# A change to a kernel

A Trainium2 kernel in raw Bass. Each change is traced through the code before it is run; then its result is given, and at the end why.

## The kernel

This version passes the check below. Parts that the changes do not touch are left out, as marked.

~~~python
from contextlib import ExitStack
import numpy as np
import concourse.bass as bass
from concourse import mybir
P = 128
F32 = mybir.dt.float32
BF16 = mybir.dt.bfloat16
U32 = mybir.dt.uint32
ALU = mybir.AluOpType
ACT = mybir.ActivationFunctionType
AX = mybir.AxisListType.X
BATCH, SEQ, DIM = 8, 256, 128
TOKENS = BATCH * SEQ
TILES = TOKENS // P
DEPTH, STATE, CONV, RANK = 4, 16, 4, 8
INNER = 2 * DIM
HALVES = INNER // P
BANK = 512
# ... lines 19 to 23 left out
CH_TILES = 4
CH = CH_TILES * P
CHUNKS = TILES // CH_TILES
# ... lines 27 to 30 left out
HEADS, HD = 16, 8
STRIPS = 4
HGROUPS = HEADS // STRIPS
STRIP = P // STRIPS
# ... lines 35 to 40 left out
class Steps:
    def __init__(self, sem, names):
        self.sem, self.names = sem, names.split()
        self.n = len(self.names)
        assert len(set(self.names)) == self.n
# ... lines 46 to 49 left out
def need(eng, sem, value):
    if not isinstance(value, int) or value > 0:
        eng.wait_ge(sem, value)
class Core:
    def __init__(self, nc, ctx):
        self.nc, self.ctx = nc, ctx
        self.resid = self.sb("resid", [P, TILES, DIM])
        self.normed = self.sb("normed", [P, TILES, DIM])
        self.ident = self.sb("ident", [P, P])
        self.stats = self.sb("stats", [P, TILES, 6])
        self.meanvar = self.sb("meanvar", [P, TILES, 2])
        self.lnvar = self.sb("lnvar", [P, TILES])
        self.rstd = self.sb("rstd", [P, TILES])
        self.eps = self.sb("eps", [P, 1])
        self.one = self.sb("one", [P, 1])
        self.wgT = self.sb("wgT", [P, FTILES * P])
        self.wuT = self.sb("wuT", [P, FTILES * P])
        self.wdT = self.sb("wdT", [P, FTILES, DIM])
        self.ring = ctx.enter_context(nc.psum_tensor("ring", [P, 4 * BANK], F32))
        self.acc = ctx.enter_context(nc.psum_tensor("acc", [P, 4 * BANK], F32))
    def sb(self, name, shape, dt=F32, ctx=None):
        return (ctx or self.ctx).enter_context(self.nc.sbuf_tensor(name, shape, dt))
    def sem(self, name):
        return self.ctx.enter_context(self.nc.semaphore(name))
    def steps(self, name, names):
        return Steps(self.sem(name), names)
class LayerNorm:
    def __init__(self, core, tag):
        self.core = core
        self.dve = core.steps(f"{tag}_norm_vector", "stats moments normed")
        self.act = core.steps(f"{tag}_norm_scalar", "log rstd")
# ... lines 81 to 95 left out
    def scalar(self, a):
        nc, c = self.core.nc, self.core
        self.dve.wait(a, "moments")
        nc.scalar.activation(c.lnvar[:, :], c.meanvar[:, :, 1], ACT.Ln, bias=c.eps[:, :]).then_inc(self.act.sem, 1)
# ... lines 100 to 105 left out
SG = 4
NSUB = NPAIR * SUBS
HALF = P // 2
CHAN = CONV + 3 + STATE
CB, DTB, DSKIP, ALOG = CONV, CONV + 1, CONV + 2, CONV + 3
XP_COLS = 64
C_ROW, B_ROW = 16, 32
DECAYS, HIDS = 4, 3
class Ring:
    def __init__(self, core, banks):
        self.banks = banks
        self.s_full = core.sem("ring_bank_filled")
        self.s_act, self.s_dve = core.sem("ring_bank_read_by_scalar"), core.sem("ring_bank_read_by_vector")
        self.order, self.nth, self.reader = [], {}, {}
        for n in range(-1, NPAIR + 1):
            self.plan(n)
        counts = {True: 0, False: 0}
        for use in self.order:
            counts[self.by_vector(use)] += 1
            self.reader[use] = counts[self.by_vector(use)]
    def plan(self, n):
        def use(kind, m):
            if 0 <= m < NPAIR:
                self.nth[kind, m] = len(self.order)
                self.order.append((kind, m))
# ... lines 131 to 139 left out
    def bank(self, kind, n):
        at = self.nth[kind, n] % 2
        return self.banks[:, at * BANK:(at + 1) * BANK]
    def wait_free(self, t, kind, n):
        at = self.nth[kind, n] - 2
        if at >= 0:
            self.wait_read(t, *self.order[at])
    def wait_filled(self, eng, kind, n):
        eng.wait_ge(self.s_full, self.nth[kind, n] + 1)
    def wait_read(self, eng, kind, n):
        use = (kind, n)
        eng.wait_ge(self.s_dve if self.by_vector(use) else self.s_act, self.reader[use])
def mamba_stage(core, x, w_xi, w_z, w_xp, w_dt, w_out, chan, ident_in, c_rows, diag_rows):
# ... lines 153 to 155 left out
    with ExitStack() as stage:
        def sb(name, shape, dt=F32):
            return core.sb(name, shape, dt, stage)
# ... lines 159 to 206 left out
        def tiles(p):
# ... lines 208 to 227 left out
        with nc.Block(no_gpsimd_drain=True) as block:
            @block.sync
            def _(sp):
                def weights(la):
                    b = la % 2
                    sp.dma_start(wxi[:, b, :], w_xi[la]).then_inc(s_wxi, 16)
                    sp.dma_start(ch[:, b, :, :], chan[la]).then_inc(s_chan, 16)
                    sp.dma_start(wx[:, b, :, :], w_xp[la]).then_inc(s_w, 16)
                    for e in range(2):
                        sp.dma_start(wd[e * HALF:e * HALF + RANK, b, :], w_dt[la]).then_inc(s_w, 16)
                    sp.dma_start(wz[:, b, :], w_z[la]).then_inc(s_w, 16)
                    sp.dma_start(wo[:, b, :, :], w_out[la]).then_inc(s_w, 32)
                def c_store(n):
                    ring.wait_read(sp, "xp", n)
                    for e in range(2):
                        at = e * HALF + C_ROW
                        for q in range(2):
                            dst = c_rows[n % 2, :, e, :].rearrange("s (j q r) -> s q j r", j=2, q=2)[:, q]
                            sp.dma_start(dst, in_time(bc[at:at + STATE, n % 2, :])[:, :, q]).then_inc(s_scr, 16)
                    sp.wait_ge(s_scr, 64 * (n + 1))
                def c_spread(n, g):
                    if n:
                        sp.wait_ge(s_prod, (n - 1) * SUBS + 4 * g + 4)
                    rows = c_rows[n % 2, g * SG:(g + 1) * SG].rearrange("s e t -> s (e t)")
                    sp.dma_start(c_rep[:, g, :, :], rows.unsqueeze(0).broadcast_to([P, SG, PT])).then_inc(s_crep[g], 16)
                def b_store(n):
                    if n >= NPAIR:
                        return
                    ring.wait_read(sp, "bt1", n)
                    if n >= 2:
                        for half in s_bd:
                            sp.wait_ge(half, SG // 2 * (n - 1) * 16)
                    z = diag_rows[n % 2]
                    (row, _), (block, _), (one, _) = z.ap
                    for j in range(2):
                        dst = bass.AP(z.tensor, z.offset + j * HALF * row, [[row + SG * one, HALF], [block, SG * 4], [one, SG]])
                        sp.dma_start(dst, b_t[j * HALF:(j + 1) * HALF, n % 2, :, :]).then_inc(s_diag_rows, 16)
                def diagonals(G):
# ... lines 266 to 268 left out
                    sp.wait_ge(s_diag_rows, 32 * (n + 1))
                    need(sp, s_inj, 4 * (G - 1))
                    sp.dma_start(b_diag[:, G % 2], diag_rows[n % 2, :, 4 * g:4 * g + 4, :]).then_inc(s_bd[G % 2], 16)
                def zero_rows():
                    sp.wait_ge(s_zero, 1)
                    for i in range(2):
                        sp.dma_start(diag_rows[i], prod[:, 0].rearrange("p h s n -> p (h s n)").rearrange("p (a n) -> p a n", n=HALF * SG)).then_inc(s_rows0, 16)
                sp.dma_start(core.resid[:, tiles(0), :], x_t[:, tiles(0), :]).then_inc(s_x[0], 16)
                sp.dma_start(ident[:, :], ident_in).then_inc(s_const, 16)
                weights(0)
                for p in range(1, PAIRS):
                    sp.dma_start(core.resid[:, tiles(p), :], x_t[:, tiles(p), :]).then_inc(s_x[p], 16)
# ... lines 281 to 283 left out
                sp.wait_ge(s_rows0, 32)
# ... lines 285 to 290 left out
                for n in range(NPAIR):
                    diagonals(4 * n + 2)
                    if n + 1 < NPAIR:
                        c_store(n + 1)
                        c_spread(n + 1, 0)
                        if n % PAIRS == 0 and lay(n) + 1 < DEPTH:
                            if n:
                                ring.wait_filled(sp, "out", n - 1)
# ... lines 299 to 306 left out
            def _(t):
# ... lines 308 to 322 left out
                def conv(n, taps):
# ... lines 324 to 328 left out
                    for k in taps:
                        for i in range(2):
                            rows = slice(i * HALF, (i + 1) * HALF)
# ... lines 332 to 352 left out
                def bt(n):
                    for e in range(2):
                        ring.wait_free(t, f"bt{e}", n)
                        ring.wait_read(t, "xp", n)
                        at = slice(e * HALF + B_ROW, e * HALF + B_ROW + STATE)
# ... lines 358 to 361 left out
                def dt(n):
# ... lines 363 to 365 left out
                    for h in range(HALVES):
                        for e in range(2):
                            at = slice(e * HALF, e * HALF + RANK)
# ... lines 369 to 395 left out
                def inject(K):
# ... lines 397 to 399 left out
                    need(t, s_scan, K - 1)
# ... lines 401 to 404 left out
                    for q in range(2):
                        for j in range(2):
                            rows = slice(j * HALF, (j + 1) * HALF)
                            at = j * BANK + q * HALF * SG
# ... lines 409 to 414 left out
                def skip(n):
                    need(t, s_gated, n)
                    t.wait_ge(s_diag, lay(n) + 1)
                    ring.wait_read(t, "conv1", n)
                    for i in range(2):
                        rows = slice(i * HALF, (i + 1) * HALF)
                        for h in range(HALVES):
                            last = nc.tensor.matmul(y[h * HALF:(h + 1) * HALF, i * BANK:(i + 1) * BANK], diag_d[rows, lay(n) % 2, h, :],
                                                    u[rows, n % 2, h, :], start=True, stop=False, skip_group_check=True)
                    last.then_inc(s_skip, 1)
                def add_states(G, part):
                    if part == 0:
                        t.wait_ge(s_prod, 4 * G + 4)
                    for s in (2 * part, 2 * part + 1):
                        for i in range(2):
                            rows = slice(i * HALF, (i + 1) * HALF)
                            for h in range(HALVES):
                                last = nc.tensor.matmul(y[h * HALF:(h + 1) * HALF, i * BANK:(i + 1) * BANK], ident[rows, rows],
# ... lines 433 to 488 left out
            def _(a):
                def first_norm(p):
                    a.wait_ge(s_mom, p + 1)
                    nc.scalar.activation(core.lnvar[:, tiles(p)], core.meanvar[:, tiles(p), 1], ACT.Ln, bias=core.eps[:, :]).then_inc(s_log0, 1)
                    a.wait_ge(s_log0, p + 1)
                    nc.scalar.activation(core.rstd[:, tiles(p)], core.lnvar[:, tiles(p)], ACT.Exp, scale=-0.5).then_inc(s_rstd, 1)
                def first_copy(p):
                    a.wait_ge(s_turn, p + 1)
                    src = core.acc[:, p * BANK:(p + 1) * BANK].rearrange("p (b t) -> p b t", b=2)
                    nc.scalar.activation(cur[:, seqs(p), :], src, ACT.Copy).then_inc(s_cur0, 1)
# ... lines 499 to 504 left out
                def read_xi(n):
                    for h in range(HALVES):
# ... lines 507 to 510 left out
                        src = ring.bank(kind, n).rearrange("p (b t) -> p b t", b=2)
                        nc.scalar.activation(xpad[:, h, :, CONV - 1:], src, ACT.Copy).then_inc(ring.s_act, 1)
                def silu_u(n):
                    for h in range(HALVES):
                        kind = f"conv{h}"
                        if h == 0:
                            need(a, s_skip, n - 1)
                            need(a, s_du, n - 1)
                        ring.wait_filled(a, kind, n)
                        nc.scalar.activation(u[:, n % 2, h, :], ring.bank(kind, n), ACT.Silu,
                                             bias=ch[:, lay(n) % 2, h, CB:CB + 1]).then_inc(ring.s_act, 1)
# ... lines 522 to 524 left out
                def read_xp(n):
# ... lines 526 to 528 left out
                    src = ring.bank("xp", n)[:, 0:SEQ].rearrange("p (j q r) -> p j q r", j=2, q=2)
                    nc.scalar.activation(in_time(bc[:, n % 2, :]), src, ACT.Copy).then_inc(ring.s_act, 1)
                def read_bt(n):
                    if n >= 2:
                        a.wait_ge(s_diag_rows, 32 * (n - 1))
                    for e in range(2):
                        ring.wait_filled(a, f"bt{e}", n)
                        dst = b_t[:, n % 2].rearrange("p (g a) s -> p g a s", g=SG)[:, :, 2 * e:2 * e + 2, :].rearrange("p g q s -> p q g s")
                        src = ring.bank(f"bt{e}", n)[:, 0:2 * STATE].rearrange("p (q g s) -> p q g s", q=2, s=SG)
                        nc.scalar.activation(dst, src, ACT.Copy).then_inc(ring.s_act, 1)
                def read_dt(n):
                    for e in range(2):
                        kind = f"dt{e}"
                        ring.wait_filled(a, kind, n)
                        for h in range(HALVES):
                            last = nc.scalar.activation(delta[:, n % 2, h, e * SEQ:(e + 1) * SEQ], ring.bank(kind, n)[:, h * SEQ:(h + 1) * SEQ],
                                                        ACT.Identity, bias=ch[:, lay(n) % 2, h, DTB:DTB + 1])
                        last.then_inc(ring.s_act, 1)
                def softplus(n):
# ... lines 548 to 550 left out
                    nc.scalar.activation(soft[:, :, :], soft[:, :, :], ACT.Ln, bias=core.one[:, :]).then_inc(s_log, 1)
                def read_z(n):
                    for i in range(2):
                        kind = f"z{i}"
                        need(a, s_gated, n - 1)
                        ring.wait_filled(a, kind, n)
                        nc.scalar.activation(gate[:, n % 2, i, :], ring.bank(kind, n), ACT.Copy).then_inc(ring.s_act, 1)
                def read_out(n):
                    ring.wait_filled(a, "out", n)
                    src = ring.bank("out", n).rearrange("p (b t) -> p b t", b=2)
                    nc.scalar.activation(cur[:, seqs(n % PAIRS), :], src, ACT.Copy).then_inc(ring.s_act, 1)
                def read_dut(n):
                    for e in range(2):
                        kind = f"dut{e}"
                        need(a, s_inj, (n - 1) * SUBS)
                        ring.wait_filled(a, kind, n)
                        nc.scalar.activation(du_t[:, n % 2, e, :], ring.bank(kind, n), ACT.Copy).then_inc(ring.s_act, 1)
                def decays(K):
# ... lines 569 to 574 left out
                    need(a, s_scan, K - DECAYS + 1)
# ... lines 576 to 632 left out
            def _(v):
# ... lines 634 to 653 left out
                def clamp(n):
                    ring.wait_read(v, "dt1", n)
                    need(v, s_delta, n)
# ... lines 657 to 660 left out
                def scans(K):
                    v.wait_ge(s_inj, K + 1)
                    v.wait_ge(s_dec, K + 1)
                    need(v, s_prod, K - HIDS + 1)
                    rows = inj[:, K % 2, :].rearrange("p (t s) -> p s t", s=SG)
                    for s in range(SG):
                        last = nc.vector.tensor_tensor_scan(hid[:, K % HIDS, s, :], decay[:, K % DECAYS, s, :], rows[:, s, :], 0.0,
                                                            ALU.mult, ALU.add)
# ... lines 669 to 676 left out
                def add_out(n):
                    ring.wait_filled(v, "out", n)
                    at = core.resid[:, tiles(n % PAIRS), :].rearrange("p t d -> p (t d)")
                    nc.vector.tensor_tensor(at, at, ring.bank("out", n), ALU.add).then_inc(ring.s_dve, 1)
# ... lines 681 to 683 left out
                nc.vector.tensor_tensor(ident_pair[:, :], ident[:, 0:HALF], ident[:, HALF:P], ALU.add).then_inc(s_mask, 1)
# ... lines 685 to 708 left out
            def _(p):
# ... lines 710 to 719 left out
                def products(K):
# ... lines 721 to 724 left out
                    if K % 4 == 0:
                        p.wait_ge(s_crep[g], 16 * (n + 1))
                        need(p, s_sum, K // 4 - 1)
                    at = slice(e * SEQ, (e + 1) * SEQ)
# ... lines 729 to 742 left out
class Rounder:
    def __init__(self, core, sb, tag, blocks, depth=2):
        self.core, self.blocks, self.depth = core, blocks, depth
        self.peak = sb(f"{tag}_peak", [P, depth, blocks])
        self.scale = sb(f"{tag}_scale", [P, depth, blocks])
        self.inv = sb(f"{tag}_inv", [P, depth, blocks])
        self.value = sb(f"{tag}_value", [P, depth, blocks * BLK])
        self.step = sb(f"{tag}_step", [P, depth, blocks * BLK])
        self.s_scales = core.steps(f"{core.stage}_{tag}_scales", "max scale inverse below")
        self.s_normal = core.sem(f"{core.stage}_{tag}_normalised")
        self.s_exponent = core.sem(f"{core.stage}_{tag}_exponent")
        self.s_step = core.sem(f"{core.stage}_{tag}_step")
        self.s_round = core.steps(f"{core.stage}_{tag}_rounds", "shifted rounded")
        self.s_dequant = core.sem(f"{core.stage}_{tag}_dequantised")
# ... lines 757 to 760 left out
    def vector_scales(self, v, src, c):
        nc, i, done = self.core.nc, c % self.depth, self.s_scales
        need(v, self.s_dequant, c - self.depth + 1)
        nc.vector.tensor_reduce(self.peak[:, i, :], src, AX, ALU.max, apply_absolute_value=True).then_inc(done.sem, 1)
# ... lines 765 to 770 left out
    def pool_normal(self, p, src, c):
        i = c % self.depth
        self.s_scales.wait(p, "below", c)
        need(p, self.s_dequant, c - self.depth + 1)
        self.core.nc.gpsimd.tensor_tensor(self.blocked(self.value[:, i, :]), src, self.spread(self.inv[:, i, :]),
# ... lines 776 to 783 left out
    def scalar_step(self, a, c):
        i = c % self.depth
        a.wait_ge(self.s_exponent, c + 1)
        self.core.nc.scalar.activation(self.step[:, i, :], self.step[:, i, :], ACT.Relu, bias=self.core.minus_step[:, :],
                                       scale=HALF_STEP).then_inc(self.s_step, 1)
    def vector_round(self, v, c):
# ... lines 790 to 792 left out
        nc.vector.scalar_tensor_tensor(value, step, HALF_STEP, value, ALU.add, ALU.add).then_inc(self.s_round.sem, 1)
# ... lines 794 to 800 left out
class Weights:
    def __init__(self, core, sb, tag, w_ffn):
        self.core, self.w_ffn = core, w_ffn
        self.raw = sb("raw", [P, WCOLS])
        self.deq = sb("deq", [P, WCOLS])
        self.s_raw = core.sem(f"{tag}_weights_loaded")
        self.pe = core.steps(f"{tag}_weights_tensor", "transposed")
        self.act = core.steps(f"{tag}_weights_scalar", "gate up down")
        self.quant = Rounder(core, sb, "w", WCOLS // BLK)
        self.blocks = self.quant.blocked(self.raw[:, :])
    def load(self, sp):
        sp.dma_start(self.raw[:, :], self.w_ffn).then_inc(self.s_raw, 16)
# ... lines 813 to 831 left out
        nc, core, ring, acc = self.core.nc, self.core, self.core.ring, self.core.acc
# ... lines 833 to 838 left out
def ffn_stage(core, tag, w_ffn=None, attention=None):
    nc, ring, acc, ident = core.nc, core.ring, core.acc, core.ident
    core.stage = tag
    with ExitStack() as stage:
        def sb(name, shape, dt=F32):
            return core.sb(f"{tag}_{name}", shape, dt, stage)
        xq = sb("xq", [P, 2, CH])
        xqT = sb("xqT", [P, 2, CH])
# ... lines 847 to 850 left out
        core.minus_step = sb("minus_step", [P, 1])
# ... lines 852 to 856 left out
        qx = Rounder(core, sb, "x", CH // BLK)
        qh = Rounder(core, sb, "h", HCOLS // BLK, 4)
        weights = Weights(core, sb, tag, w_ffn) if w_ffn is not None else None
        def bank(t, n):
            return t[:, n * BANK:(n + 1) * BANK]
# ... lines 862 to 867 left out
        def chunk_blocks(c):
            return normed_blocks[:, c * (CH // BLK):(c + 1) * (CH // BLK), :]
        def tiles(c):
            return slice(c * CH_TILES, (c + 1) * CH_TILES)
        with nc.Block(no_gpsimd_drain=True) as block:
            @block.sync
            def _(sp):
                if weights:
                    weights.load(sp)
                if attention:
                    attention.load(sp)
            @block.vector
            def _(v):
# ... lines 881 to 898 left out
                def hidden(k):
                    need(v, qh.s_normal, k - 1)
# ... lines 901 to 907 left out
                def add(k):
                    v.wait_ge(s_down, k + 1)
                    at = resid_flat[:, k * 2 * P:(k + 1) * 2 * P]
                    nc.vector.tensor_tensor(at, at, down_bank, ALU.add).then_inc(s_add, 1)
# ... lines 912 to 933 left out
                for k in range(HSTEPS + 3):
# ... lines 935 to 946 left out
                    if k >= 4:
                        add(k - 4)
                for k in range(HSTEPS - 1, HSTEPS):
                    add(k)
            @block.gpsimd
            def _(p):
                def x_normal(c):
                    qx.pool_normal(p, chunk_blocks(c), c)
                def x_dequant(c):
                    need(p, s_xT, c - 1)
# ... lines 957 to 959 left out
                def h_dequant(k):
                    need(p, s_hT, k - 1)
# ... lines 962 to 983 left out
            def _(t):
                def turn_x(c):
                    t.wait_ge(qx.s_dequant, c + 1)
                    need(t, s_xTc, c)
# ... lines 988 to 990 left out
                def gate_up(k):
                    c = k // 2
                    t.wait_ge(s_xTc, c + 1)
                    for i in range(2):
                        n = 2 * k + i
                        need(t, s_silu, n - 1)
                        at = xqT[:, c % 2, (n % CH_TILES) * P:(n % CH_TILES + 1) * P]
                        nc.tensor.matmul(gate_bank[i][:, 0:FFN], at, core.wgT[:, 0:FFN], start=True, stop=True)
                        need(t, s_h, n - 1)
                        nc.tensor.matmul(up_bank[i][:, 0:FFN], at, core.wuT[:, 0:FFN], start=True, stop=True).then_inc(s_gu, 1)
                def turn_h(k):
                    t.wait_ge(qh.s_dequant, k + 1)
                    need(t, s_hTc, k)
# ... lines 1004 to 1008 left out
                def down(k):
                    t.wait_ge(s_hTc, k + 1)
                    need(t, s_add, k)
# ... lines 1012 to 1031 left out
            def _(a):
                def rstd(c):
                    a.wait_ge(s_mom, c + 1)
                    nc.scalar.activation(core.lnvar[:, tiles(c)], core.meanvar[:, tiles(c), 1], ACT.Ln, bias=core.eps[:, :]).then_inc(s_log, 1)
                    a.wait_ge(s_log, c + 1)
                    nc.scalar.activation(core.rstd[:, tiles(c)], core.lnvar[:, tiles(c)], ACT.Exp, scale=-0.5).then_inc(s_rstd, 1)
                def copy_x(c):
                    a.wait_ge(s_xT, c + 1)
                    need(a, s_gu, (c - 1) * CH_TILES)
                    nc.scalar.activation(xqT[:, c % 2, :], ring[:, 0:CH], ACT.Copy).then_inc(s_xTc, 1)
                def gate(k):
                    for i in range(2):
                        n = 2 * k + i
                        a.wait_ge(s_gu, n + 1)
                        need(a, s_h, n - 1)
                        nc.scalar.activation(silu[:, i, :], gate_bank[i][:, 0:FFN], ACT.Silu).then_inc(s_silu, 1)
                def copy_h(k):
                    a.wait_ge(s_hT, k + 1)
                    need(a, s_down, k - 1)
# ... lines 1051 to 1080 left out
GROUPS = UNITS // 2
CH_BATCH = CH // SEQ
MAX_ROW = 2 * HD
S_LEAD, PV_LAG, TURN_LAG, OUT_LAG = 3, 3, 4, 12
ITERATIONS = range(-S_LEAD, UNITS + 6)
class Banks:
    def __init__(self, core):
        ring, acc = core.ring, core.acc
        self.space = {"s0": ring[:, 0:2 * BANK], "s1": ring[:, 2 * BANK:4 * BANK], "t0": acc[:, 0:BANK], "t1": acc[:, BANK:2 * BANK],
                      "v": acc[:, 2 * BANK:3 * BANK], "a": acc[:, 3 * BANK:4 * BANK]}
        self.s_full = {n: core.sem(f"att_bank_{n}_filled") for n in self.space}
# ... lines 1092 to 1098 stand in the diff
                        "mix": "a", "x": "a", "q": "a", "k": "a", "ctx": "a"}[kind]
                self.use(name, kind, n)
    def use(self, name, kind, n):
        self.at[kind, n] = (name, self.uses[name])
        self.uses[name] += 1
    def bank(self, kind, n):
        return self.space[self.at[kind, n][0]]
    def wait_free(self, t, kind, n):
        name, nth = self.at[kind, n]
        need(t, self.s_read[name], nth)
    def fill(self, last, kind, n):
        last.then_inc(self.s_full[self.at[kind, n][0]], 1)
    def wait_filled(self, eng, kind, n):
        name, nth = self.at[kind, n]
        eng.wait_ge(self.s_full[name], nth + 1)
    def read(self, last, kind, n):
        last.then_inc(self.s_read[self.at[kind, n][0]], 1)
    def wait_read(self, eng, kind, n):
        name, nth = self.at[kind, n]
        eng.wait_ge(self.s_read[name], nth + 1)
def iteration(u):
    per, at = 2 * GROUPS // CHUNKS, []
# ... lines 1121 to 1124 left out
    piece("t0", u, UNITS)
    piece("t1", u, UNITS)
    if u % 2:
# ... lines 1128 to 1131 left out
        if 0 <= u and u % per == 9:
            piece("v", u // per + 1, CHUNKS)
    else:
        piece("turn", (u - TURN_LAG) // 2, GROUPS)
        if (u - OUT_LAG) % 8 == 0:
            piece("ctx", (u - OUT_LAG) // 8, BATCH)
        for kind, when in (("x", 2), ("q", 6), ("k", 8)):
            if 0 <= u and u % per == when:
# ... lines 1140 to 1160 stand in the diff
        for a in range(2):
            for j in range(STRIPS):
                count = self.pos[a].shape[1]
# ... lines 1164 to 1169 stand in the diff
    nc, ident = core.nc, core.ident
    qk = tiles.qk
    with ExitStack() as stage:
        def sb(name, shape, dt=F32):
            return core.sb(f"att_{name}", shape, dt, stage)
        ident_b = sb("ident_b", [P, P], BF16)
        mask_b = sb("mask_b", [P, 2, P], BF16)
        xT = sb("xT", [P, CH])
        dense = sb("dense", [P, 2, CH])
        vals = sb("v", [P, TILES, HEADS, HD + 1])
        npk = sb("npk", [P, 2, 2, P])
        probs = sb("probs", [P, 3, STRIPS, BANK])
        mixed = sb("mixed", [P, 2, SEQ])
        inv = sb("inv", [P, 2, 2, STRIPS])
        ctx = sb("ctx", [P, 2, 2, DIM])
# ... lines 1185 to 1188 left out
        s_strip = sem("att_strips_loaded")
        s_bias = sem("att_out_bias_added")
        s_causal, s_inv = sem("att_causal"), sem("att_inverse")
        banks = Banks(core)
        per = 2 * GROUPS // CHUNKS
        def chunk(c):
            return slice(c * CH_TILES, (c + 1) * CH_TILES)
        def where(u):
            return u // 8, u // 2 % HGROUPS, [2 * (u % 2), 2 * (u % 2) + 1]
        def strip(j):
            return slice(j * STRIP, j * STRIP + MAX_ROW + 1)
        def score_bank(u):
            return banks.bank("s", u).rearrange("p (h n) -> p h n", h=2)
        def diagonal(ap):
            return ap.rearrange("p h (c n) -> p h c n", n=P)[:, :, 0::2, :]
# ... lines 1204 to 1210 stand in the diff
                            dst = qk[j * STRIP:j * STRIP + HD, a, c].rearrange("p g b n -> p g (b n)")
                            sp.dma_start(dst, dense[j * STRIP:(j + 1) * STRIP, a, :]).then_inc(s_strip, 16)
            @block.tensor
            def _(t):
                def turn_x(c):
                    banks.wait_free(t, "x", c)
                    t.wait_ge(s_norm, c + 1)
                    for i in range(CH_TILES):
                        last = nc.tensor.transpose(banks.bank("x", c)[:, i * P:(i + 1) * P], core.normed[:, c * CH_TILES + i, :], ident[:, :])
                    banks.fill(last, "x", c)
                def project(a, c):
                    kind = "qk"[a]
# ... lines 1223 to 1228 stand in the diff
                    for i in range(CH_TILES):
                        last = nc.tensor.matmul(banks.bank("v", c)[:, i * P:(i + 1) * P], xT[:, i * P:(i + 1) * P], tiles.wqkv[:, 2, :],
                                                start=True, stop=True)
                    banks.fill(last, "v", c)
                def mask_scores(u):
# ... lines 1234 to 1237 left out
                def score(u, i, tile):
                    b, g, js = where(u)
                    q, k = (qk[strip(js[i]), a, b // CH_BATCH, g, b % CH_BATCH, :] for a in range(2))
# ... lines 1241 to 1244 left out
                def score_turned(u, i, tile):
                    b, g, js = where(u)
                    q, k = (qk[strip(js[i]), a, b // CH_BATCH, g, b % CH_BATCH, :] for a in range(2))
                    out = banks.bank(f"t{i}", u)
                    if tile == 0:
                        banks.wait_free(t, f"t{i}", u)
                        nc.tensor.matmul(out[:, 0:SEQ], k[:, 0:P], q, start=True, stop=True)
                    else:
                        banks.fill(nc.tensor.matmul(out[:, SEQ:SPAN], k[:, P:], q[:, P:], start=True, stop=True), f"t{i}", u)
# ... lines 1254 to 1260 stand in the diff
                    for tile in (1, 0):
                        for i in range(2):
                            if scored:
                                last = score(s, i, tile)
                                if (tile, i) == (0, 1):
                                    banks.fill(last, "s", s)
                            if turned:
                                score_turned(u, i, 1 - tile)
                def turn_peaks(g):
# ... lines 1270 to 1274 left out
                    banks.fill(last, "peak", g)
                def mix(g):
# ... lines 1277 to 1279 left out
                    b, hg = g // HGROUPS, g % HGROUPS
                    banks.wait_read(t, "v", b // CH_BATCH)
                    om = banks.bank("mix", g)
                    for c in range(2):
                        for j in range(STRIPS):
                            rows = slice(j * STRIP, j * STRIP + HD + 1)
                            v = vals[:, 2 * b + c, hg * STRIPS + j, :]
# ... lines 1287 to 1291 left out
                    banks.fill(last, "mix", g)
                def turn_mixed(g):
# ... lines 1294 to 1297 left out
                    banks.fill(last, "turn", g)
                def turn_context(b):
                    banks.wait_free(t, "ctx", b)
                    banks.wait_read(t, "turn", HGROUPS * (b + 1) - 1)
                    for c in range(2):
                        last = nc.tensor.transpose(banks.bank("ctx", b)[:, c * P:(c + 1) * P], ctx[:, b % 2, c, :], ident[:, :])
                    banks.fill(last, "ctx", b)
                def project_out(b):
                    banks.wait_free(t, "proj", b)
                    banks.wait_read(t, "ctx", b)
                    for c in range(2):
                        last = nc.tensor.matmul(banks.bank("proj", b)[:, c * P:(c + 1) * P], ctxT[:, c * P:(c + 1) * P], tiles.wp[:, :],
                                                start=True, stop=True)
# ... lines 1311 to 1318 stand in the diff
                    work = iteration(u)
                    both_scores(u + S_LEAD, u)
                    for kind, n in work:
                        if kind == "peak":
                            turn_peaks(n)
                        if kind == "mix":
# ... lines 1325 to 1333 left out
                        if kind == "q":
                            project(0, n)
                        if kind == "k":
                            project(1, n)
# ... lines 1338 to 1340 left out
            def _(v):
# ... lines 1342 to 1348 left out
                    last.then_inc(s_mom, 1)
                def normalise(c):
                    v.wait_ge(s_mom, c + 1)
                    v.wait_ge(s_rstd, c + 1)
                    for i in range(c * CH_TILES, (c + 1) * CH_TILES):
# ... lines 1354 to 1359 stand in the diff
                    src = banks.bank("v", c).rearrange("p (t h d) -> p t h d", t=CH_TILES, d=HD)
                    bias = tiles.bv[:, :].rearrange("p (h d) -> p h d", d=HD).unsqueeze(1).broadcast_to([P, CH_TILES, HEADS, HD])
                    banks.read(nc.vector.tensor_tensor(dst, src, bias, ALU.add), "v", c)
                def peaks(u):
                    b, hg, js = where(u)
                    g, at = u // 2, slice(js[0] * STRIP + MAX_ROW, js[1] * STRIP + MAX_ROW + 1, STRIP)
# ... lines 1366 to 1370 left out
                    banks.read(last, "s", u)
                def add_row(g):
                    b, hg = g // HGROUPS, g % HGROUPS
                    banks.wait_filled(v, "peak", g)
                    q = qk[:, 0, b // CH_BATCH, hg, b % CH_BATCH, :]
                    banks.read(nc.vector.tensor_tensor(q, q, banks.bank("peak", g)[:, 0:SEQ], ALU.add), "peak", g)
                def normalise_heads(g):
                    b, hg = g // HGROUPS, g % HGROUPS
# ... lines 1379 to 1381 left out
                    src = banks.bank("turn", g)[:, 0:SEQ].rearrange("p (c j r) -> p c j r", c=2, j=STRIPS)
                    nc.vector.reciprocal(inv[:, g % 2], src[:, :, :, HD]).then_inc(s_inv, 1)
                    v.wait_ge(s_inv, g + 1)
                    dst = ctx[:, b % 2, :, hg * STRIP:(hg + 1) * STRIP].rearrange("p c (j d) -> p c j d", d=HD)
                    scale = inv[:, g % 2].unsqueeze(3).broadcast_to([P, 2, STRIPS, HD])
                    banks.read(nc.vector.tensor_tensor(dst, src[:, :, :, 0:HD], scale, ALU.mult), "turn", g)
                def add_out(b):
                    banks.wait_filled(v, "proj", b)
                    v.wait_ge(s_bias, b // CH_BATCH + 1)
                    at = core.resid[:, 2 * b:2 * b + 2, :].rearrange("p c d -> p (c d)")
                    banks.read(nc.vector.tensor_tensor(at, at, banks.bank("proj", b)[:, 0:SEQ], ALU.add), "proj", b)
# ... lines 1393 to 1398 stand in the diff
                    work = iteration(u)
                    for kind, n in work:
                        if kind == "peak":
                            add_row(n)
                    if 0 <= u and u % per == 2 and u // per + 1 < CHUNKS:
                        normalise(u // per + 1)
# ... lines 1405 to 1414 left out
                    if 0 <= u and u % per == 0 and u // per + 1 < CHUNKS:
                        moments(u // per + 1)
            @block.gpsimd
            def _(p):
                zero = p.to_reg(0.0)
                def causal(u):
                    g, js = u // 2, where(u)[2]
                    banks.wait_read(p, "t0", u)
                    banks.wait_read(p, "t1", u)
                    at = probs[:, g % 3, js[0]:js[1] + 1, :].rearrange("p h (c n) -> p (h c) n", n=2 * P)[:, :, 0:P]
                    nc.gpsimd.affine_select(at, at, [[0, 4], [1, P]], ALU.is_ge, zero, base=0, channel_multiplier=-1).then_inc(s_causal, 1)
                def out_bias(c):
                    p.wait_ge(s_norm, c + 1)
                    at = core.resid[:, chunk(c), :]
                    nc.gpsimd.tensor_tensor(at, at, tiles.bp[:, :].unsqueeze(1).broadcast_to([P, CH_TILES, DIM]), ALU.add).then_inc(s_bias, 1)
                nc.gpsimd.memset(npk[:, :, :, :], 0.0).then_inc(s_npk, 1)
                nc.gpsimd.memset(vals[:, :, :, HD:HD + 1], 1.0).then_inc(s_ones, 1)
                tiles.wait(p)
                nc.gpsimd.tensor_copy(ident_b[:, :], ident[:, :]).then_inc(s_maskb, 1)
                nc.gpsimd.tensor_copy(mask_b[:, :, :], tiles.mask[:, :].unsqueeze(1).broadcast_to([P, 2, P])).then_inc(s_maskb, 1)
                out_bias(0)
                for u in range(UNITS):
                    causal(u)
                    if u % per == 3 and u // per + 1 < CHUNKS:
                        out_bias(u // per + 1)
            @block.scalar
            def _(a):
                def rstd(c):
                    a.wait_ge(s_mom, c + 1)
                    nc.scalar.activation(core.lnvar[:, chunk(c)], core.meanvar[:, chunk(c), 1], ACT.Ln, bias=core.eps[:, :]).then_inc(s_log, 1)
                    a.wait_ge(s_log, c + 1)
                    nc.scalar.activation(core.rstd[:, chunk(c)], core.lnvar[:, chunk(c)], ACT.Exp, scale=-0.5).then_inc(s_rstd, 1)
                def copy_x(c):
                    banks.wait_filled(a, "x", c)
                    if c:
                        banks.wait_filled(a, "v", c - 1)
                    banks.read(nc.scalar.activation(xT[:, :], banks.bank("x", c), ACT.Copy), "x", c)
# ... lines 1452 to 1458 stand in the diff
                    if g >= 3:
                        banks.wait_filled(a, "mix", g - 3)
                    for i in range(2):
                        banks.wait_filled(a, f"t{i}", u)
                        banks.read(nc.scalar.activation(probs[:, g % 3, js[i], 0:SPAN], banks.bank(f"t{i}", u)[:, 0:SPAN], ACT.Exp, scale=SCALE),
                                   f"t{i}", u)
                def copy_mixed(g):
# ... lines 1466 to 1468 left out
                    banks.read(nc.scalar.activation(mixed[:, g % 2, :], banks.bank("mix", g)[:, 0:SEQ], ACT.Copy), "mix", g)
                def copy_context(b):
                    banks.wait_filled(a, "ctx", b)
                    if b:
                        banks.wait_filled(a, "proj", b - 1)
                    banks.read(nc.scalar.activation(ctxT[:, :], banks.bank("ctx", b)[:, 0:SEQ], ACT.Copy), "ctx", b)
                nc.scalar.preload_act_table_set(EXP_LOG)
# ... lines 1476 to 1483 stand in the diff
                    if 0 <= u and u % per == 1 and u // per + 1 < CHUNKS:
                        rstd(u // per + 1)
                    for kind, n in iteration(u):
                        if kind == "mix":
                            copy_mixed(n)
                        if kind == "x":
                            copy_x(n)
                        if kind == "q":
                            add_bias(0, n)
                        if kind == "k":
# ... lines 1494 to 1506 stand in the diff
            attention_stage(core, tiles)
        if stages >= 4:
            ffn_stage(core, "ffn2")
        store_stage(core, out)
def store_stage(core, out):
    s_out = core.sem("output_stored")
    with core.nc.Block() as block:
        @block.sync
        def _(sp):
            sp.dma_start(out.rearrange("b (c p) d -> p (b c) d", p=P), core.resid[:, :, :]).then_inc(s_out, 16)
            sp.wait_ge(s_out, 16)
def mamba_arrays(in_w, conv_w, conv_b, xp_w, dt_w, dt_b, a_log, d_skip, out_w):
    f = np.float32
    w_in = in_w.transpose(0, 2, 1)
    w_xi = np.ascontiguousarray(w_in[:, :, 0:INNER])
    w_z = np.ascontiguousarray(w_in[:, :, INNER:])
    def turned(m):
        return m.reshape(DEPTH, HALVES, 2, HALF, -1).transpose(0, 2, 1, 3, 4).reshape(DEPTH, INNER, -1)
    xp = turned(xp_w.transpose(0, 2, 1)).reshape(DEPTH, 2, P, RANK + 2 * STATE).transpose(0, 2, 1, 3)
    w_xp = np.zeros((DEPTH, P, HALVES, XP_COLS), f)
    w_xp[..., 0:RANK] = xp[..., 0:RANK]
    w_xp[..., B_ROW:B_ROW + STATE] = xp[..., RANK:RANK + STATE]
    w_xp[..., C_ROW:C_ROW + STATE] = xp[..., RANK + STATE:]
    w_dt = np.ascontiguousarray(turned(dt_w).transpose(0, 2, 1))
    w_out = np.ascontiguousarray(out_w.transpose(0, 2, 1).reshape(DEPTH, HALVES, P, DIM).transpose(0, 2, 1, 3))
    chan = np.concatenate([conv_w, turned(conv_b[..., None]), turned(dt_b[..., None]), turned(d_skip[..., None]), turned(a_log)], axis=2)
    chan = np.ascontiguousarray(chan.reshape(DEPTH, HALVES, P, CHAN).transpose(0, 2, 1, 3))
    return {"w_xi": w_xi, "w_z": w_z, "w_xp": w_xp, "w_dt": w_dt, "w_out": w_out, "chan": chan}
def ffn_array(w_gate, w_up, w_down):
    w = np.zeros((P, WCOLS), np.float32)
    for n, m in enumerate((w_gate, w_up)):
# ... lines 1538 to 1540 left out
    return {"w_ffn": w}
def attention_arrays(w_qkv, b_qkv, w_proj, b_proj, pos_independent):
    def by_strip(m):
        return m.reshape(HGROUPS, STRIPS, HD, -1).transpose(1, 2, 0, 3).reshape(DIM, -1)
    wq, wk, wv = w_qkv.reshape(3, DIM, DIM)
    bq, bk, bv = b_qkv.reshape(3, DIM)
    dims = DIM // 2
    freqs = 1.0 / HOPE_BASE ** (np.arange(dims, dtype=np.float64) / dims)
    active = min(int(np.sum(freqs * 2 * np.pi * SEQ >= 1.0)), dims - DIM // 4)
    per_head = dims // HEADS
    assert active == per_head * (HEADS // 2)
    at = np.arange(SEQ)[None, :] * freqs[:active, None].astype(np.float32).astype(np.float64)
    pairs = pos_independent.reshape(HEADS // 2, HD)
    pos = np.zeros((2, STRIPS, STRIP - HD, HGROUPS, SEQ), np.float32)
    for h in range(HEADS):
        j, g = h % STRIPS, h // STRIPS
        if h < HEADS // 2:
            t = at[h * per_head:(h + 1) * per_head]
            pos[0, j, 0:per_head, g] = (np.cos(t) + np.sin(t)) / SCALE
            pos[0, j, per_head:HD, g] = (np.sin(t) - np.cos(t)) / SCALE
            pos[1, j, 0:per_head, g] = np.cos(t)
            pos[1, j, per_head:HD, g] = np.sin(t)
        else:
            pos[0, j, 0:HD, g] = pairs[h - HEADS // 2][:, None]
# ... lines 1565 to 1571 stand in the diff
        "b_v": bv, "b_p": b_proj, "pos_q": pos[0], "pos_k": np.ascontiguousarray(pos[1, :, 0:HD + 1]),
        "mask_in": np.where(np.tri(P, dtype=bool), 0, NEG).astype(np.float32),
        "ident_in": np.eye(P, dtype=np.float32),
    }
def kernel(**inputs):
    from concourse import bacc
    from concourse.bass_utils import run_bass_kernel_spmd
    w = {k: np.asarray(v) for k, v in inputs.items()}
    a, b = (lambda name: w["L0_attn_a_" + name]), (lambda name: w["L0_attn_b_" + name])
    arrays = {"x": np.ascontiguousarray(a("x"))}
# ... lines 1582 to 1584 left out
    arrays |= attention_arrays(b("w_qkv"), b("b_qkv"), b("w_proj"), b("b_proj"), b("pos_independent"))
    nc = bacc.Bacc("TRN2", target_bir_lowering=False, num_devices=1)
    aps = {n: nc.dram_tensor(f"in_{n}", v.shape, mybir.dt.from_np(v.dtype), kind="ExternalInput").ap() for n, v in arrays.items()}
    out = nc.dram_tensor("out", (BATCH, SEQ, DIM), F32, kind="ExternalOutput").ap()
    build(nc, **aps, out=out)
    r = run_bass_kernel_spmd(nc, [{f"in_{n}": v for n, v in arrays.items()}], core_ids=[0])
    return r.results[0]["out"]
~~~

## The check

Each version is built for the chip and then run in the instruction-level simulator with its race detector on. The run must end, and the outputs must be finite and agree with the reference within bounds. A version can fail by a data race, a semaphore race, a deadlock, NaN or inf, wrong values, a read of memory that it has not written, or a refusal by the build. The simulator fills memory that was never written with NaN and refuses most reads of bytes that still belong to an earlier tile. The race detector takes semaphore waits and drains, with what follows from them, as order. Queue order serves between TensorE's matmuls and transposes, except in the row-tile case below; on another engine it does not order a compute instruction's write after an earlier compute instruction's read, whatever the distance. It also counts as data races, when nothing orders them, two engines on one PSUM bank and 32-partition quadrant, reads included; two matmuls from different row tiles of one tiling mode into one bank and quadrant; and two Pool instructions in which different Q7 cores both read or both write the same 16 partitions, the cores being counted from each operand's start partition. A wait on an engine's compute instruction covers its earlier compute instructions. Most reads of SBUF or PSUM bytes last written under another tensor's name are refused, padding included.

## Change 1, to the kernel above

~~~diff
--- before.py
+++ after.py
@@ -1092,7 +1092,9 @@
         self.s_read = {n: core.sem(f"att_bank_{n}_read") for n in self.space}
         self.uses = {n: 0 for n in self.space}
         self.at = {}
-        self.use("a", "x", 0), self.use("t0", "q", 0), self.use("t1", "k", 0), self.use("v", "v", 0)
+        self.use("a", "x", 0), self.use("v", "v", 0)
+        for kind, name in (("q0", "s1"), ("q1", "s0"), ("q2", "t0"), ("k2", "t1"), ("q3", "s1")):
+            self.use(name, kind, 0)
         for u in ITERATIONS:
             for kind, n in iteration(u):
                 name = {"s": f"s{n % 2}", "t0": "t0", "t1": "t1", "peak": "v", "turn": "v", "proj": "v", "v": "v",
@@ -1140,21 +1142,22 @@
                 piece(kind, u // per + 1, CHUNKS)
     return at
 class AttentionTiles:
-    LOADS = 6 + 2 * STRIPS
-    def __init__(self, core, w_qkv, w_p, b_qk, b_v, b_p, pos_q, pos_k, mask_in):
+    LOADS = 7 + 4 * STRIPS
+    def __init__(self, core, w_qkv, w_p, b_qk, b_v, b_p, pos_q, pos_k, w_strip, b_strip, mask_in):
         self.wqkv = core.sb("att_wqkv", [P, 3, DIM])
+        self.wstrip = core.sb("att_wstrip", [P, 2, HGROUPS, P])
         self.wp = core.sb("att_wp", [P, DIM])
         self.bqk = core.sb("att_bqk", [P, 2])
         self.bv = core.sb("att_bv", [P, DIM])
         self.bp = core.sb("att_bp", [P, DIM])
         self.mask = core.sb("att_mask", [P, P])
         self.qk = core.sb("att_qk", [P, 2, CHUNKS, HGROUPS, CH_BATCH, SEQ])
-        self.pos = [pos_q, pos_k]
+        self.pos, self.b_strip = [pos_q, pos_k], b_strip
         self.s_load = core.sem("att_loaded")
-        self.plain = [(self.wqkv[:, :, :], w_qkv), (self.wp[:, :], w_p), (self.bqk[:, :], b_qk),
+        self.plain = [(self.wqkv[:, :, :], w_qkv), (self.wstrip[:, :, :, :], w_strip), (self.wp[:, :], w_p), (self.bqk[:, :], b_qk),
                       (self.bv[:, :], b_v.unsqueeze(0).broadcast_to([P, DIM])),
                       (self.bp[:, :], b_p.unsqueeze(0).broadcast_to([P, DIM])), (self.mask[:, :], mask_in)]
-        assert len(self.plain) + 2 * STRIPS == self.LOADS
+        assert len(self.plain) + 4 * STRIPS == self.LOADS
     def load(self, sp):
         for dst, src in self.plain:
             sp.dma_start(dst, src).then_inc(self.s_load, 16)
@@ -1164,6 +1167,8 @@
                 rows = slice(j * STRIP + HD, j * STRIP + HD + count)
                 src = self.pos[a][j].unsqueeze(1).broadcast_to([count, CHUNKS, HGROUPS * CH])
                 sp.dma_start(self.qk[rows, a].rearrange("p c g b n -> p c (g b n)"), src).then_inc(self.s_load, 16)
+                first = self.qk[j * STRIP:j * STRIP + HD, a, 0].rearrange("p g b n -> p (g b n)")
+                sp.dma_start(first, self.b_strip[a, j]).then_inc(self.s_load, 16)
     def wait(self, eng):
         eng.wait_ge(self.s_load, self.LOADS * 16)
 def attention_stage(core, tiles):
@@ -1204,7 +1209,7 @@
         with nc.Block(no_gpsimd_drain=True) as block:
             @block.sync
             def _(sp):
-                for c in range(CHUNKS):
+                for c in range(1, CHUNKS):
                     for a, kind in enumerate("qk"):
                         banks.wait_read(sp, kind, c)
                         for j in range(STRIPS):
@@ -1223,6 +1228,16 @@
                     banks.wait_free(t, kind, c)
                     banks.wait_read(t, "x", c)
                     banks.fill(nc.tensor.matmul(banks.bank(kind, c), tiles.wqkv[:, a, :], xT[:, :], start=True, stop=True), kind, c)
+                def project_strips(g):
+                    banks.wait_read(t, "x", 0)
+                    for a in range(2):
+                        kind = "k2" if (a, g) == (1, 2) else f"q{g}"
+                        if a == 0 or g == 2:
+                            banks.wait_free(t, kind, 0)
+                        at = a * BANK if g != 2 else 0
+                        last = nc.tensor.matmul(banks.bank(kind, 0)[:, at:at + BANK], tiles.wstrip[:, a, g, :], xT[:, :], start=True, stop=True)
+                        if a == 1 or g == 2:
+                            banks.fill(last, kind, 0)
                 def project_v(c):
                     banks.wait_free(t, "v", c)
                     banks.wait_read(t, "x", c)
@@ -1254,7 +1269,10 @@
                 def both_scores(s, u):
                     scored, turned = 0 <= s < UNITS, 0 <= u < UNITS
                     if scored:
-                        t.wait_ge(s_strip, 2 * STRIPS * 16 * (s // per + 1))
+                        if s < per:
+                            banks.wait_read(t, "k2" if where(s)[1] == 2 else f"q{where(s)[1]}", 0)
+                        else:
+                            t.wait_ge(s_strip, 2 * STRIPS * 16 * (s // per))
                         mask_scores(s)
                     if turned:
                         banks.wait_read(t, "peak", u // 2)
@@ -1311,8 +1329,8 @@
                     banks.fill(last, "proj", b)
                 tiles.wait(t)
                 turn_x(0)
-                project(0, 0)
-                project(1, 0)
+                for g in range(HGROUPS):
+                    project_strips(g)
                 project_v(0)
                 t.wait_ge(s_maskb, 2)
                 for u in ITERATIONS:
@@ -1354,6 +1372,13 @@
                         last = nc.vector.tensor_scalar(core.normed[:, i, :], core.resid[:, i, :], core.meanvar[:, i, 0:1],
                                                        core.rstd[:, i:i + 1], ALU.subtract, ALU.mult)
                     last.then_inc(s_norm, 1)
+                def add_strips(g):
+                    for a in range(2) if g == 2 else (slice(0, 2),):
+                        kind = "k2" if g == 2 and a == 1 else f"q{g}"
+                        banks.wait_filled(v, kind, 0)
+                        at = qk[:, a, 0, g].rearrange("p b n -> p (b n)") if g == 2 else qk[:, a, 0, g].rearrange("p a b n -> p a (b n)")
+                        src = banks.bank(kind, 0) if g == 2 else banks.bank(kind, 0).rearrange("p (a n) -> p a n", a=2)
+                        banks.read(nc.vector.tensor_tensor(at, at, src, ALU.add), kind, 0)
                 def values(c):
                     banks.wait_filled(v, "v", c)
                     dst = vals[:, chunk(c), :, 0:HD]
@@ -1393,6 +1418,8 @@
                 moments(0)
                 normalise(0)
                 tiles.wait(v)
+                for g in range(HGROUPS):
+                    add_strips(g)
                 values(0)
                 v.wait_ge(s_npk, 1)
                 for u in ITERATIONS:
@@ -1452,7 +1479,7 @@
                 def add_bias(m, c):
                     kind = ("q", "k")[m]
                     banks.wait_filled(a, kind, c)
-                    need(a, s_strip, 2 * STRIPS * 16 * c)
+                    need(a, s_strip, 2 * STRIPS * 16 * (c - 1))
                     banks.read(nc.scalar.activation(dense[:, m, :], banks.bank(kind, c), ACT.Identity, bias=tiles.bqk[:, m:m + 1]), kind, c)
                 def exps(u):
                     g, js = u // 2, where(u)[2]
@@ -1476,8 +1503,6 @@
                 rstd(0)
                 copy_x(0)
                 tiles.wait(a)
-                add_bias(0, 0)
-                add_bias(1, 0)
                 for u in ITERATIONS:
                     if 0 <= u < UNITS:
                         exps(u)
@@ -1494,13 +1519,13 @@
                             add_bias(1, n)
                         if kind == "ctx":
                             copy_context(n)
-def build(nc, x, w_xi, w_z, w_xp, w_dt, w_out, chan, ident_in, w_ffn, w_qkv, w_p, b_qk, b_v, b_p, pos_q, pos_k, mask_in, out, stages=4):
+def build(nc, x, w_xi, w_z, w_xp, w_dt, w_out, chan, ident_in, w_ffn, w_qkv, w_p, b_qk, b_v, b_p, pos_q, pos_k, w_strip, b_strip, mask_in, out, stages=4):
     with ExitStack() as ctx:
         core = Core(nc, ctx)
         c_rows = nc.dram_tensor("c_rows", (2, STATE, 2, SEQ), F32, kind="Internal").ap()
         diag_rows = nc.dram_tensor("diag_rows", (2, P, SG * 4, HALF * SG), F32, kind="Internal").ap()
         mamba_stage(core, x, w_xi, w_z, w_xp, w_dt, w_out, chan, ident_in, c_rows, diag_rows)
-        tiles = AttentionTiles(core, w_qkv, w_p, b_qk, b_v, b_p, pos_q, pos_k, mask_in)
+        tiles = AttentionTiles(core, w_qkv, w_p, b_qk, b_v, b_p, pos_q, pos_k, w_strip, b_strip, mask_in)
         if stages >= 2:
             ffn_stage(core, "ffn1", w_ffn, tiles)
         if stages >= 3:
@@ -1565,7 +1590,14 @@
             pos[1, j, 0:HD, g] = 1.0 / SCALE
         pos[1, j, HD, g] = 1.0
     pos = np.ascontiguousarray(np.broadcast_to(pos[..., None, :], (*pos.shape[:-1], CH_BATCH, SEQ))).reshape(2, STRIPS, STRIP - HD, -1)
+    w_strip = np.zeros((2, HGROUPS, STRIPS, STRIP, DIM), np.float32)
+    b_strip = np.zeros((2, STRIPS, HD, HGROUPS, CH), np.float32)
+    for n, (w, bias) in enumerate(((wq, bq), (wk, bk))):
+        w_strip[n, :, :, 0:HD] = w.reshape(HGROUPS, STRIPS, HD, DIM)
+        b_strip[n] = bias.reshape(HGROUPS, STRIPS, HD).transpose(1, 2, 0)[..., None]
     return {
+        "w_strip": np.ascontiguousarray(w_strip.reshape(2, HGROUPS, P, DIM).transpose(3, 0, 1, 2)),
+        "b_strip": b_strip.reshape(2, STRIPS, HD, HGROUPS * CH),
         "w_qkv": np.ascontiguousarray(np.stack([by_strip(wq).T, by_strip(wk).T, wv.T], axis=1)),
         "w_p": np.ascontiguousarray(w_proj.T),
         "b_qk": np.concatenate([by_strip(bq), by_strip(bk)], axis=1),
~~~

### Trace

1. Hunks in order.
- `Banks`: chunk-0 uses become `q0`→s1, `q1`→s0, `q2`→t0, `k2`→t1, `q3`→s1.
- `AttentionTiles`: `LOADS = 7 + 4 * STRIPS`; new `wstrip` [P, 2, 4, 128]; one more plain load.
- `load`: a DMA of `b_strip[a, j]` into `qk` rows `j*32 .. j*32+7`, chunk 0.
- sync: strip DMAs for `range(1, CHUNKS)`; `s_strip`.
- `project_strips(g)`: matmuls into s0, s1, t0, t1.
- `both_scores`: new waits; the `s_strip` value lowered by one chunk.
- tensor prologue: four `project_strips` replace `project(0, 0)`, `project(1, 0)`.
- `add_strips(g)`: VectorE adds PSUM into `qk[:, a, 0, g]`; called four times.
- `add_bias`: wait `(c - 1)`; chunk-0 calls removed.
- `build` and host: `w_strip`, `b_strip`.

2. `s_load`. Plain loads: 7. The loop over `a`, `j` has 8 trips of 2 DMAs: 16. Total 23 = 7 + 4·4, so `wait` needs 368, the full count. New SBUF is 2·4·128·4 = 4 KiB per partition; the total cannot be formed from the printed lines.

3. Bank counters. s1: `q0` nth 0, `q3` nth 1. s0: `q1` nth 0. t0: `q2` nth 0, t1: `k2` nth 0, the same count as the old `q`, `k`. Later `s` uses start at s0 nth 1 and s1 nth 2.
TensorE: g=0 fills s1 (`s_full` s1 = 1); g=1 fills s0; g=2 fills t0 and then t1; g=3 waits `s_read` s1 ≥ 1. VectorE `add_strips(0)` waits `s_full` s1 ≥ 1 and raises `s_read` s1 to 1. No cycle arises. For g≠2 `at` is 0 and 512, two banks of a two-bank space, 512 columns each, and the fill on the second matmul covers the first. `q3` overwrites s1 only after the read of `q0` completes.

4. `s_strip`. Chunk c ≥ 1 adds 8·16 = 128, giving totals 128, 256, 384. With HEADS·BATCH units in pairs, `where` gives 8 units per batch, so 64 units and 16 per chunk (`per`; `UNITS` is not printed). s=16 waits 128, s=63 waits 384. `add_bias(m, 1)` needs 0, `add_bias(m, 2)` needs 128, `add_bias(m, 3)` needs 256. Each equals a chunk's full total, so the values moved consistently.

5. Score waits for s < 16. `where(s)[1]` runs 0,0,1,1,2,2,3,3 twice. s=0 waits `s_read` s1 ≥ 1, s=2 s0 ≥ 1, s=4 t1 ≥ 1, s=6 s1 ≥ 2. At g=2 the `k2` add follows the `q2` add on VectorE, so the wait covers both. Could a `peaks` read meet the s=6 wait? All four `add_strips` precede `peaks` in VectorE's queue, so the value 2 comes from `q3`.

6. Values. `w.reshape(HGROUPS, STRIPS, HD, DIM)` gives head g·4+j, as `by_strip` does. After the transpose, `wstrip[:, a, g, :]` is [DIM, 128] with columns 8..31 of each strip zero. The output row j·32+d holds the head's dimension d; other rows receive 0. `b_strip[a, j]` is [8, 4·512], matching `first`. Operands are one PSUM input and one SBUF input on VectorE, fp32, which is legal.

7. Who writes `qk[:, a, 0, g]` before `add_strips` reads it? The read covers all 128 partitions. Writers under `att_qk`: `first` writes rows 0..7 of each strip; the `pos` DMA writes `rows = slice(j * STRIP + HD, j * STRIP + HD + count)` with `count = self.pos[a].shape[1]`.
For a=0, `pos_q` is `pos[0]`, shape (4, 24, ·): rows 8..31, so the strip is whole.
For a=1, `pos_k` is `pos[1, :, 0:HD + 1]`: count 9, rows 8..16. Rows 17..31 of each strip get no load.
The old strip DMA wrote rows 0..7 only (`dst = qk[j * STRIP:j * STRIP + HD, a, c]`), and it no longer runs for c=0.

8. Did the passing code read those rows? `add_row` reads all partitions, but `qk[:, 0, ...]`, the q side only. The scores read k through `strip(j)`, rows j·32 .. j·32+16, exactly the 17 written rows. So rows 17..31 of k were neither written nor read by any printed line. `self.pos` with 24 rows for q and 9 for k matches that usage.

9. The new read. `add_strips(0)` takes `a = slice(0, 2)`, so `at = qk[:, 0:2, 0, 0]` includes k on partitions 17..31, 49..63, 81..95 and 113..127. `nc.vector.tensor_tensor(at, at, src, ALU.add)` reads them as an input. The k side of chunk 0, group 0 is 512 floats per partition at byte offset 32768 in a tensor of 64 KiB per partition. No printed memset touches `qk`; `AttentionTiles.__init__` and `load` are printed nearly whole.

10. What do those bytes hold? `AttentionTiles` is allocated after `mamba_stage` has closed its `stage` stack, so `att_qk` is placed in space that the stage's tensors released. The stage's allocation lines are left out, so the former owner cannot be named. For this read by VectorE, bytes last written under another name are refused; bytes never written are a read of unwritten memory. Both cases fail the check the same way. Any NaN would stay in rows 17..31, which the scores do not read, so the outputs would not carry it.

11. Remaining places. Removed `add_bias(0, 0)`, `add_bias(1, 0)` took with them waits on t0 and t1 fills and their reads; `add_strips(2)` now makes those reads. `dense` is first written at c=1, with no earlier reader. `copy_x(1)` waits for the `v` fill of chunk 0, which follows the strip matmuls on TensorE, so `xT` is safe. The first `score_turned` waits `s_read` t0 ≥ 1 through `wait_free`. The free wait for `s` banks stands in `mask_scores`, whose lines are left out. `add_row(0)` rewrites q after `add_strips(0)`, ordered through the score wait, `peaks` and the `peak` fill.

12. Weighing. Counters, waits and layouts close. The one fault is the full-partition read of k rows 17..31 in `add_strips(0)`, met on every schedule, at the first new VectorE instruction of the attention stage and before any score. The forecast is a refused read of memory that this tensor never wrote.

Verdict before the run: it reads memory that it has not written, or goes out of bounds (chance of passing: 7 in 100).

### Result

The version read memory that it had not written, or went out of bounds.

~~~text
RuntimeError: Attempt to read data for sbuf tensor att_qk (id: 53) accessed memory that's potentially conflicting with
  - gate (line 71, 
~~~

## Trying a fix

Steps 7 and 9 found this fault. The message, cut after `line 71, `, names `att_qk` and the earlier tensor `gate`; line 71 is the return in `Core.sb`. The repair must load k rows 17..31; the host's `pos[1]` already holds zeros for them, and this also serves groups 1 to 3.

~~~diff
--- before.py
+++ after.py
@@ -1602,5 +1602,5 @@
         "w_p": np.ascontiguousarray(w_proj.T),
         "b_qk": np.concatenate([by_strip(bq), by_strip(bk)], axis=1),
-        "b_v": bv, "b_p": b_proj, "pos_q": pos[0], "pos_k": np.ascontiguousarray(pos[1, :, 0:HD + 1]),
+        "b_v": bv, "b_p": b_proj, "pos_q": pos[0], "pos_k": pos[1],
         "mask_in": np.where(np.tri(P, dtype=bool), 0, NEG).astype(np.float32),
         "ident_in": np.eye(P, dtype=np.float32),
~~~

`count` becomes 24 for k as for q, so the loads write all 128 partitions of `qk` before `tiles.wait(v)` passes. The added rows are zeros, the projected rows there are zero too, and `strip(j)` leaves them out of the scores. The number of DMAs stays 23 and no SBUF is added. The remaining risk is a wait or ordering fault behind the refused read, perhaps resting on left-out lines; the printed counters close. Chance of passing: 86 in 100.

The patched version passed the check.

The run confirms that chunk 0's k rows are now all written before `add_strips` reads them; the patched version was not run on a chip. The patch cures the fault, adds no order, and keeps the change whole, at the price of loading 15 more rows per k strip. The forecast's "the loads write all 128 partitions of `qk`" holds for chunk 0: in chunks 1 to 3 rows 0..7 come from the strip DMAs. The adds of groups 1 to 3 made the same read of k rows 17..31, and the patch serves them too; no other printed line reads those rows. The try's "must load" is too strong: adds on the k side limited to the rows that the loads write would also avoid the read.

## Why change 1 failed

The rule comes from the check: most reads of bytes last written under another tensor's name are refused, this add's among them, whether or not the result is used. Before the change, the short `pos_k` was safe because k was read through `strip(j)`, rows 0..16 of each strip, and `add_row` reads the q side.

Only the checker objects to the read. The add works per partition, so stale values stay in rows 17..31, which no printed score reads (not run on a chip).

The trace in hindsight. Steps 7 to 9 decided it, by setting the rows that each load writes against the 128 partitions that the new add reads. They hold, as does the offset 32768 of step 9 (4·4·2·256·4 bytes).

The first result settles the doubt in step 10: at least some of the bytes were not fresh memory, since a tensor of `mamba_stage` had owned them. It also settles step 2, since the build found room for `wstrip`.

Step 12 lays the fault to `add_strips(0)` alone; the calls for groups 1, 2 and 3 read the same unloaded rows.

Step 4 inferred 64 units and 16 per chunk without the line that sets `UNITS`, step 10 rested on the left-out allocations of `mamba_stage`, and step 11 on the left-out `mask_scores`. The patched version keeps those waits unchanged and passes.

To carry over. When a change adds a read over all partitions of a tile that was filled strip by strip, list the rows each load writes, taking counts from the host arrays' shapes, separately for each index of the tile. Rows that earlier readers skipped may never have been written, or may still hold a released tensor's data.
